# A change to a kernel

A Trainium2 kernel in Tile for eight cores. Each change is traced through the code before it is run; then its result is given, and at the end why.

## The inputs

From the reference program:

~~~python
kernel_name = 'mk_rec_standalone_d1_rec_r8_242de6'
_drawn_inputs = setup_float32
def setup_float32(seed: int=0):
    np.random.seed(seed)
    _w = jnp.asarray
    def _rec_inputs():
        import jax
        import jax.numpy as jnp
        _rk = jax.random.key(0)
        r_x = -0.000718957 + 1.00057 * jax.random.normal(jax.random.fold_in(_rk, 1), (512, 40, 32), jnp.float32)
        return r_x
    r_x = _rec_inputs()
    def _L0_rec_setup():
        import jax, jax.numpy as jnp
        import numpy as np
        B, F0, D = (256, 40, 32)
        LAYER0, LAYER1 = (128, 128)
        key = jax.random.key(0)
        k1, k2, k3 = jax.random.split(key, 3)
        x = jax.random.normal(k1, (B, F0, D), dtype=jnp.float32)
        W0 = jax.random.normal(k2, (F0, F0, LAYER0), dtype=jnp.float32) * 0.05
        b0 = jnp.zeros((LAYER0,), dtype=jnp.float32)
        W1 = jax.random.normal(k3, (F0, LAYER0 // 2, LAYER1), dtype=jnp.float32) * 0.05
        b1 = jnp.zeros((LAYER1,), dtype=jnp.float32)
        return {'x': x, 'W0': W0, 'b0': b0, 'W1': W1, 'b1': b1}
    _L0_rec_all = _L0_rec_setup()
    _L0_rec_in = {k: v for k, v in _L0_rec_all.items() if k in ('W0', 'b0', 'W1', 'b1')}
    del _L0_rec_all
    return {'r_x': r_x, 'L0_rec_W0': _L0_rec_in['W0'], 'L0_rec_b0': _L0_rec_in['b0'], 'L0_rec_W1': _L0_rec_in['W1'], 'L0_rec_b1': _L0_rec_in['b1']}
def setup_float32(seed=0):
    import zlib
    import numpy as np
    out = dict(_drawn_inputs(seed))
    spreads = {'L0_rec_b0': (0.0, 0.312), 'L0_rec_b1': (0.0, 0.1)}
    factors = {}
    for name, (base, spread) in spreads.items():
        noise = np.random.default_rng([zlib.crc32(name.encode()), seed]).standard_normal(out[name].shape)
        drawn = base * np.exp(spread * noise) if base else spread * noise
        out[name] = jnp.asarray(drawn.astype(out[name].dtype))
    for name, factor in factors.items():
        out[name] = (out[name] * factor).astype(out[name].dtype)
    return out
def setup_inputs():
    return {k: jnp.asarray(v).astype(jnp.bfloat16) for k, v in setup_float32(0).items()}
~~~

## The kernel

This version passes the check below.

~~~python
from contextlib import ExitStack
import numpy as np
import ml_dtypes
from concourse import bass, mybir
BF = mybir.dt.bfloat16
F32 = mybir.dt.float32
ACTF = mybir.ActivationFunctionType
ALU = mybir.AluOpType
AX = mybir.AxisListType
F, D, R = 40, 32, 128
NB = 64
CHUNKS = [8, 16, 16, 16, 8]
STARTS = [sum(CHUNKS[:c]) for c in range(len(CHUNKS))]
SPREAD = "PPDDD"
ORDER = """
    S:00 S:01 q:00 q:01 S:02 q:02 S:03 q:03 S:10 S:11 q:10 L0:00 L0:01 L0:02 q:11 L0:03 S:12 r0:0 S:13 q:12 h:00
    R0:0 h:01 hc:00 L0:10 q:13 S:20 hc:01 S:21 q:20 L0:11 p:00 L0:12 p:01 q:21 S:22 p:02 L0:13 q:22 p:03 L1:00 S:23
    p:04 r0:1 L1:01 q:23 R0:1 L0:20 L0:21 h:10 h:11 hc:10 L0:22 hc:11 L0:23 L1:02 r0:2 p:10 S:30 S:31 q:30 L1:03
    p:11 L1:10 q:31 p:12 L0:30 L0:31 p:13 S:32 S:33 q:32 L1:11 p:14 q:33 L0:32 R0:2 L0:33 L1:12 r0:3 p:20 L1:13 p:21
    S:40 S:41 L1:04 q:40 R0:3 q:41 L1:14 p:22 r1:0 L0:40 r1:1 L0:41 R1:0 S:42 p:23 S:43 L1:20 q:42 q:43 p:24 L0:42
    L0:43 L1:21 r0:4 p:30 L1:22 p:31 L1:30 p:32 L1:31 p:33 L1:23 p:34 L1:32 p:40 L1:24 p:41 R0:4 L1:33 r1:2 p:42
    R1:1 L1:34 R1:2 L1:40 r1:3 L1:41 R1:3 L1:42 p:43 p:44 L1:43 L1:44 r1:4 R1:4
""".split()
NT = 7
KR = 120
GD = (1, 8, 15)
GN = (7, 7, 6)
def input_shard_spec():
    return {"r_x": (("core_a", "core_b", "hbm"), None, None)}
def _pairs():
    rows = {}
    for g in range(3):
        for t in range(GN[g]):
            for p in range(39):
                rows[t, 40 * g + p] = divmod(41 * p + GD[g] + t, 40)
    for i in range(F):
        rows[6, 80 + i] = (i, i)
    assert len({frozenset(r) for r in rows.values()}) == 820
    return rows
def _consts():
    sel = np.zeros((104, 4, 128), np.float32)
    cd = np.zeros((128, NT, 56), np.float32)
    for (t, p), (i, j) in _pairs().items():
        base = 64 * (t % 2)
        sel[base + i, t // 2, p] = 1.0
        sel[base + j, t // 2, p] = 1.0
        if i == j:
            cd[p, t, 16 + i] = 2.0
        else:
            cd[p, t, 16 + i] = -1.0
            cd[p, t, 16 + j] = -1.0
    for p in range(64, 80):
        cd[p, 6, p - 64] = 1.0
    selh = np.zeros((64, 4, 128), np.float32)
    for p in range(128):
        for J in range(4):
            selh[4 * (p % 16) + J, J, p] = 1.0
    ident = np.eye(128, dtype=np.float32)
    bf = ml_dtypes.bfloat16
    return (sel.astype(bf).reshape(104, -1),
            np.concatenate([cd.reshape(128, -1), ident], 1).astype(bf),
            selh.astype(bf).reshape(64, -1))
def _ap(t, offset, dims):
    return bass.AP(tensor=t.tensor, offset=t.offset + offset, ap=[list(d) for d in dims])
def kernel(tc, ins, outs):
    nc = tc.nc
    x, w0, b0, w1, b1 = (ins[k][:] for k in ("r_x", "L0_rec_W0", "L0_rec_b0", "L0_rec_W1", "L0_rec_b1"))
    w0_rows = w0.rearrange("i j s -> (i j) s")
    out = outs[0][:, :].rearrange("(r p) f -> p r f", r=8)
    c_sel, c_rest, c_selh = _consts()
    d_sel = nc.inline_tensor(c_sel, name="c_sel")
    d_rest = nc.inline_tensor(c_rest, name="c_rest")
    d_selh = nc.inline_tensor(c_selh, name="c_selh")
    NC = len(CHUNKS)
    ncol = [nb * D for nb in CHUNKS]
    colsl = [slice(s * D, (s + nb) * D) for s, nb in zip(STARTS, CHUNKS)]
    bsl = [slice(s, s + nb) for s, nb in zip(STARTS, CHUNKS)]
    rw = lambda r: r * R
    LO = 1386
    SCR = 2360 - LO
    with (
        tc.sbuf_pool(name="const", bufs=1) as cp,
        tc.sbuf_pool(name="work", bufs=2) as wp,
        tc.tile_pool(name="scr", bufs=1, space=bass.MemoryType.DRAM) as dp,
        tc.psum_pool(name="ps_a", bufs=2) as pa,
        tc.psum_pool(name="ps_b", bufs=1) as pb,
        tc.psum_pool(name="ps_c", bufs=2) as pc,
        ExitStack() as late,
    ):
        xd = [dp.tile([F, n], BF, name=f"xd{c}") for c, n in enumerate(ncol)]
        hd = [dp.tile([64, n], BF, name=f"hd{c}") for c, n in enumerate(ncol)]
        wd = dp.tile([SCR, R], BF, name="wd")
        sel = cp.tile([104, 4, 128], BF, name="sel")
        rest = cp.tile([128, NT * 56 + 128], BF, name="rest")
        cd = rest[:, 0:NT * 56].rearrange("p (t m) -> p t m", t=NT)
        ident = rest[:, NT * 56:]
        selh = cp.tile([64, 4, 128], BF, name="selh")
        xt = [cp.tile([104, n], BF, name=f"xt{c}") for c, n in enumerate((*ncol[:3], sum(ncol[3:])))]
        wn = cp.tile([KR, NT, 128], BF, name="wn")
        wt = cp.tile([KR, NT, 128], BF, name="wt")
        v = cp.tile([KR, NT, 128], BF, name="v")
        w1s = [cp.tile([128, 4, 128], BF, name=f"w1s{i}") for i in range(5)]
        bias_b = cp.tile([128, 2], BF, name="bias_b")
        bias = cp.tile([128, 2], F32, name="bias")
        xa = [cp.tile([128, 5, n], BF, name=f"xa{c}") for c, n in enumerate(ncol)]
        ysum0 = cp.tile([128, NB], BF, name="ysum0")
        ysum1 = cp.tile([128, NB], BF, name="ysum1")
        junk = cp.tile([128, 512], BF, name="junk")
        def xcols(c):
            return (xt[c], slice(0, ncol[c])) if c < 3 else (xt[3], slice(colsl[c].start - colsl[3].start, colsl[c].stop - colsl[3].start))
        late.enter_context(tc.manual_schedule())
        def load_x(e, t, b_lo, nb, part):
            e.dma_start(out=xt[t][part:part + F, :].rearrange("p (b d) -> p b d", d=D),
                        in_=_ap(x, b_lo * F * D, [[D, F], [F * D, nb], [1, D]]))
        def load_xd(e, c):
            e.dma_start(out=xd[c][:].rearrange("i (b d) -> i b d", d=D),
                        in_=_ap(x, STARTS[c] * F * D, [[D, F], [F * D, CHUNKS[c]], [1, D]]))
        def load_xa(e, c):
            e.dma_start(out=xa[c][:].rearrange("p i n -> p (i n)"),
                        in_=xd[c][:].rearrange("(a i) n -> a (i n)", i=5)[:, None, :].to_broadcast([8, 16, 5 * ncol[c]]))
        def upper(e, g):
            e.dma_start(out=wn[40 * g:40 * g + 39, 0:GN[g], :].rearrange("p t s -> p (t s)"),
                        in_=_ap(w0, rw(GD[g]), [[rw(41), 39], [1, rw(GN[g])]]))
        def lower(e, g):
            n = 40 - GD[g] - GN[g] + 1
            e.dma_start(out=wt[40 * g:40 * g + n, 0:GN[g], :],
                        in_=_ap(w0, rw(40 * GD[g]), [[rw(41), n], [rw(40), GN[g]], [1, R]]))
        def lower_wrapped(e, g):
            n = 40 - GD[g] - GN[g] + 1
            e.dma_start(out=wt[40 * g + n:40 * g + 39, 0:GN[g], :],
                        in_=_ap(wd[:], rw(40 * GD[g] + 41 * n - LO), [[rw(41), 39 - n], [rw(40), GN[g]], [1, R]]))
        def load_w1(e, i):
            e.dma_start(out=w1s[i][:].rearrange("p j s -> p (j s)"),
                        in_=_ap(w1, rw(64 * i), [[rw(320), 8], [rw(4), 16], [1, 4 * R]]))
        sp_, ac, po = nc.sync, nc.scalar, nc.gpsimd
        nc.vector.memset(wn[:], 0.0)
        nc.vector.memset(wt[:], 0.0)
        nc.vector.memset(junk[:], 0.0)
        sp_.dma_start(out=wd[1599 - LO:SCR, :], in_=w0_rows[0:SCR - 1599 + LO, :])
        ac.dma_start(out=wd[0:1599 - LO, :], in_=w0_rows[LO:1599, :])
        load_x(sp_, 0, 0, CHUNKS[0], 0)
        ac.dma_start(out=sel[:].rearrange("p t m -> p (t m)"), in_=d_sel[:, :])
        load_x(sp_, 0, 0, CHUNKS[0], 64)
        ac.dma_start(out=rest[:], in_=d_rest[:, :])
        upper(po, 0)
        upper(po, 1)
        upper(po, 2)
        po.dma_start(out=wn[80:120, 6, :], in_=_ap(w0, 0, [[rw(41), 40], [1, R]]))
        lower(sp_, 0)
        lower(po, 1)
        lower(po, 2)
        lower_wrapped(sp_, 0)
        lower_wrapped(sp_, 1)
        lower_wrapped(sp_, 2)
        load_xd(po, 0)
        load_x(sp_, 1, STARTS[1], CHUNKS[1], 0)
        load_x(sp_, 1, STARTS[1], CHUNKS[1], 64)
        sp_.dma_start(out=selh[:].rearrange("p j m -> p (j m)"), in_=d_selh[:, :])
        with nc.allow_non_contiguous_dma(reason="biases"):
            po.dma_start(out=bias_b[:, 0:1], in_=_ap(b0, 0, [[1, 128], [1, 1]]))
        load_xa(sp_, 0)
        load_w1(po, 0)
        load_x(sp_, 2, STARTS[2], CHUNKS[2], 0)
        load_x(sp_, 2, STARTS[2], CHUNKS[2], 64)
        load_w1(sp_, 1)
        load_xd(po, 1)
        load_w1(sp_, 2)
        load_w1(po, 3)
        load_w1(sp_, 4)
        load_xd(po, 2)
        load_xa(sp_, 1)
        with nc.allow_non_contiguous_dma(reason="biases"):
            po.dma_start(out=bias_b[:, 1:2], in_=_ap(b1, 0, [[1, 128], [1, 1]]))
        load_x(sp_, 3, STARTS[3], NB - STARTS[3], 0)
        load_x(sp_, 3, STARTS[3], NB - STARTS[3], 64)
        for c in range(3, NC):
            load_xd(po, c)
        for c in range(2, NC):
            load_xa(po, c)
        z, z1, r0, h0, h1, hr, sps = {}, {}, {}, {}, {}, {}, {}
        def sums(c, k):
            if k == 0:
                z[c] = wp.tile([128, NT, ncol[c]], BF, name="z", bufs=3)
            xs, cs = xcols(c)
            sps[c, k] = pa.tile([128, 2, 512], F32, name="sp", tag="sp")
            for t in range(2 * k, min(2 * k + 2, NT)):
                base = 64 * (t % 2)
                nc.tensor.matmul(sps[c, k][:, t % 2, :ncol[c]], lhsT=sel[base:base + F, k, :],
                                 rhs=xs[base:base + F, cs], start=True, stop=True)
        def squares(c, k):
            m = min(2, NT - 2 * k)
            nc.scalar.activation(z[c][:, 2 * k:2 * k + m, :], sps[c, k][:, 0:m, :ncol[c]], ACTF.Square)
        def layer0(c, k):
            if k == 0:
                h0[c] = pb.tile([128, 512], F32, name="h0", tag="h0")
            for t in range(2 * k, min(2 * k + 2, NT)):
                nc.tensor.matmul(h0[c][:, :ncol[c]], lhsT=v[:, t, :], rhs=z[c][0:KR, t, :], start=t == 0, stop=t == NT - 1)
        def relu0(c):
            r0[c] = wp.tile([128, ncol[c]], BF, name="r0", bufs=3)
            nc.scalar.activation(r0[c][:], h0[c][:, :ncol[c]], ACTF.Relu, bias=bias[:, 0:1], scale=0.5)
        def spread_mm(c, k):
            n = ncol[c]
            if k == 0:
                hr[c] = wp.tile([128, 4, n], BF, name="hr", bufs=3)
            if c == 0:
                ps = pc.tile([128, 2, n], F32, name="sph", tag="h1")[:]
            else:
                ps = pa.tile([128, 2, 512], F32, name="sp", tag="sp")[:, :, :n]
            sps[c, "h", k] = ps
            for q in range(2):
                nc.tensor.matmul(ps[:, q, :], lhsT=selh[:, 2 * k + q, :], rhs=r0[c][0:64, :], start=True, stop=True)
        def spread_cp(c, k, e):
            (e.copy if e is nc.scalar else e.tensor_copy)(hr[c][:, 2 * k:2 * k + 2, :], sps[c, "h", k])
        def spread_dma(c):
            hr[c] = wp.tile([128, 4, ncol[c]], BF, name="hr", bufs=3)
            nc.sync.dma_start(out=hd[c][:], in_=r0[c][0:64, :])
            nc.sync.dma_start(out=hr[c][:].rearrange("p j n -> p (j n)"),
                              in_=hd[c][:].rearrange("(b j) n -> b (j n)", j=4)[None, :, :].to_broadcast([8, 16, 4 * ncol[c]]))
        def reduce_d(dst, src):
            with nc.allow_low_precision("sums are accumulated in fp32 and rounded once"):
                nc.vector.tensor_reduce(dst, src.rearrange("p (b d) -> p b d", d=D), axis=AX.X, op=ALU.add)
        def red0(c):
            reduce_d(ysum0[64:128, bsl[c]], r0[c][64:128, :])
        def product(c, i):
            n = ncol[c]
            z1[c, i] = wp.tile([128, 4, n], BF, name="z1", bufs=8)
            nc.vector.tensor_mul(z1[c, i][:], hr[c][:], xa[c][:, i, None, :].to_broadcast([128, 4, n]))
        def layer1(c, i):
            n = ncol[c]
            if i == 0:
                h1[c] = pc.tile([128, 512], F32, name="h1", tag="h1")
            for J in range(4):
                nc.tensor.matmul(h1[c][:, :n], lhsT=w1s[i][:, J, :], rhs=z1[c, i][:, J, :], start=(i, J) == (0, 0), stop=(i, J) == (4, 3))
        def relu1(c):
            r0[c, 1] = wp.tile([128, ncol[c]], BF, name="r1")
            nc.scalar.activation(r0[c, 1][:], h1[c][:, :ncol[c]], ACTF.Relu, bias=bias[:, 1:2])
        def red1(c):
            reduce_d(ysum1[:, bsl[c]], r0[c, 1][:])
        def send(lo, hi, k):
            n = hi - lo
            yp = pb.tile([n, 192], F32, name="yp", tag="misc")
            nc.tensor.matmul(yp[:, 0:64], lhsT=ysum0[64:128, lo:hi], rhs=ident[64:128, 64:128], start=True, stop=True)
            nc.tensor.matmul(yp[:, 64:192], lhsT=ysum1[:, lo:hi], rhs=ident[:, :], start=True, stop=True)
            nc.vector.tensor_copy(mine[k][:], yp[:])
            cc.remote_dma_broadcast_einops(every[k][:], mine[k][:], remote_sem=cc.sems[k], repeat="R p f -> S p R f")
        def store(lo, hi, k):
            cc.wait_inc(cc.sems[k], 16, acquire=[every[k][:]])
            nc.sync.dma_start(out=out[lo:hi], in_=every[k][:])
        warm = pb.tile([128, 512], F32, name="warm", tag="h0")
        def keep_warm(k):
            for _ in range(k):
                nc.tensor.matmul(warm[:], lhsT=junk[:, 0:128], rhs=junk[:], start=True, stop=True)
        keep_warm(6)
        dps = pb.tile([128, 128], F32, name="dps", tag="misc")
        nc.scalar.activation(junk[:, 0:1], junk[:, 1:2], ACTF.Square)
        def pair_weights():
            nc.vector.tensor_add(v[:], wn[:], wt[:])
            nc.vector.tensor_copy(bias[:, 0:1], bias_b[:, 0:1])
            for t in range(NT):
                nc.tensor.matmul(dps[64:120, :], lhsT=cd[0:KR, t, :], rhs=v[:, t, :], start=t == 0, stop=t == NT - 1)
            nc.vector.tensor_copy(v[64:120, 6, :], dps[64:120, :])
        def second_bias():
            nc.vector.tensor_copy(bias[:, 1:2], bias_b[:, 1:2])
        def start_h(c):
            relu0(c)
            if SPREAD[c] == "D":
                spread_dma(c)
        stages = {
            "S": sums, "q": squares, "L0": layer0, "r0": start_h, "h": spread_mm,
            "hc": lambda c, k: spread_cp(c, k, (nc.vector, nc.scalar)[k]),
            "p": product, "L1": layer1, "r1": relu1, "R0": red0, "R1": red1,
        }
        before = {"S:02": lambda: keep_warm(2), "L0:00": pair_weights, "r1:0": second_bias}
        last = STARTS[NC - 1]
        sent = False
        cc = None
        for n_done, item in enumerate(ORDER):
            name, at = item.split(":")
            at = [int(a) for a in at]
            if item == "p:20":
                every = [cp.tile([n, 8, 192], BF, name=f"every{n}") for n in (last, NB - last)]
                mine = [cp.tile([n, 192], BF, name=f"mine{n}") for n in (last, NB - last)]
                cc = late.enter_context(tc.collective(
                    replica_groups=[list(range(8))], shared_outs=[e[:] for e in every], sems=2))
            if item in before:
                before[item]()
            stages[name](*at)
            if not sent and name == "L1" and {f"R0:{NC - 2}", f"R1:{NC - 2}"} <= set(ORDER[:n_done]):
                send(0, last, 0)
                sent = True
        if not sent:
            send(0, last, 0)
        store(0, last, 0)
        send(last, NB, 1)
        store(last, NB, 1)
~~~

## The check

Each version is built for the chip and then run in the instruction-level simulator with its race detector on. The run must end, and the outputs must be finite and agree with the reference within bounds. A version can fail by a data race, a semaphore race, a deadlock, NaN or inf, wrong values, a read of memory that it has not written, or a refusal by the build. The simulator fills memory that was never written with NaN and refuses most reads of bytes that still belong to an earlier tile. Tile gives a tile its slot at its first write; tiles of one tag take their slots in the order in which the code first writes them, while other ready work may be reordered; a deadlock over slots is found when the kernel is built. The race detector takes semaphore waits and drains, with what follows from them, as order. Queue order serves between TensorE's matmuls and transposes, except in the row-tile case below; on another engine it does not order a compute instruction's write after an earlier compute instruction's read, whatever the distance. It also counts as data races, when nothing orders them, two engines on one PSUM bank and 32-partition quadrant, reads included; two matmuls from different row tiles of one tiling mode into one bank and quadrant; and two Pool instructions in which different Q7 cores both read or both write the same 16 partitions, the cores being counted from each operand's start partition. A wait on an engine's compute instruction covers its earlier compute instructions. Most reads of SBUF or PSUM bytes last written under another tensor's name are refused, padding included.

## Change 1, to the kernel above

~~~diff
--- before.py
+++ after.py
@@ -9,17 +9,17 @@
 AX = mybir.AxisListType
 F, D, R = 40, 32, 128
 NB = 64
-CHUNKS = [8, 16, 16, 16, 8]
+CHUNKS = [8, 8, 16, 16, 16]
 STARTS = [sum(CHUNKS[:c]) for c in range(len(CHUNKS))]
-SPREAD = "PPDDD"
+SPREAD = "PDDDD"
 ORDER = """
-    S:00 S:01 q:00 q:01 S:02 q:02 S:03 q:03 S:10 S:11 q:10 L0:00 L0:01 L0:02 q:11 L0:03 S:12 r0:0 S:13 q:12 h:00
-    R0:0 h:01 hc:00 L0:10 q:13 S:20 hc:01 S:21 q:20 L0:11 p:00 L0:12 p:01 q:21 S:22 p:02 L0:13 q:22 p:03 L1:00 S:23
-    p:04 r0:1 L1:01 q:23 R0:1 L0:20 L0:21 h:10 h:11 hc:10 L0:22 hc:11 L0:23 L1:02 r0:2 p:10 S:30 S:31 q:30 L1:03
-    p:11 L1:10 q:31 p:12 L0:30 L0:31 p:13 S:32 S:33 q:32 L1:11 p:14 q:33 L0:32 R0:2 L0:33 L1:12 r0:3 p:20 L1:13 p:21
-    S:40 S:41 L1:04 q:40 R0:3 q:41 L1:14 p:22 r1:0 L0:40 r1:1 L0:41 R1:0 S:42 p:23 S:43 L1:20 q:42 q:43 p:24 L0:42
-    L0:43 L1:21 r0:4 p:30 L1:22 p:31 L1:30 p:32 L1:31 p:33 L1:23 p:34 L1:32 p:40 L1:24 p:41 R0:4 L1:33 r1:2 p:42
-    R1:1 L1:34 R1:2 L1:40 r1:3 L1:41 R1:3 L1:42 p:43 p:44 L1:43 L1:44 r1:4 R1:4
+    S:00 S:01 q:00 q:01 S:02 q:02 S:03 q:03 S:10 S:11 q:10 L0:00 q:11 L0:01 L0:02 S:12 L0:03 q:12 S:13 q:13 r0:0
+    S:20 S:21 R0:0 q:20 h:00 L0:10 hc:002 L0:11 q:21 L0:12 L0:13 S:22 h:01 r0:1 S:23 q:22 hc:012 L0:20 R0:1 L0:21
+    q:23 p:00 L0:22 p:01 L0:23 S:30 p:02 r0:2 S:31 L1:00 p:03 q:30 p:04 L1:01 q:31 L1:02 R0:2 L0:30 S:32 S:33 p:10
+    q:32 L0:31 p:11 L1:03 q:33 p:12 L0:32 p:13 L0:33 L1:04 r0:3 p:14 S:40 r1:0 S:41 R0:3 q:40 L1:10 p:20 L1:11 q:41
+    L0:40 R1:0 S:42 p:21 S:43 q:42 L1:12 L0:41 p:22 q:43 L0:42 L0:43 p:23 L1:13 r0:4 L1:14 p:24 L1:20 r1:1 L1:21
+    p:30 L1:22 p:31 L1:30 p:32 L1:23 R1:1 p:33 L1:24 R0:4 L1:31 r1:2 p:34 L1:32 R1:2 p:40 L1:33 p:41 L1:34 L1:40
+    p:42 r1:3 L1:41 R1:3 p:43 L1:42 p:44 L1:43 L1:44 r1:4 R1:4
 """.split()
 NT = 7
 KR = 120
@@ -267,11 +267,12 @@
                 spread_dma(c)
         stages = {
             "S": sums, "q": squares, "L0": layer0, "r0": start_h, "h": spread_mm,
-            "hc": lambda c, k: spread_cp(c, k, (nc.vector, nc.scalar)[k]),
+            "hc": lambda c, k, e: spread_cp(c, k, (None, nc.scalar, nc.vector)[e]),
             "p": product, "L1": layer1, "r1": relu1, "R0": red0, "R1": red1,
         }
         before = {"S:02": lambda: keep_warm(2), "L0:00": pair_weights, "r1:0": second_bias}
         last = STARTS[NC - 1]
+        early = {f"R{q}:{c}" for c in range(NC - 1) for q in range(2)}
         sent = False
         cc = None
         for n_done, item in enumerate(ORDER):
@@ -285,7 +286,7 @@
             if item in before:
                 before[item]()
             stages[name](*at)
-            if not sent and name == "L1" and {f"R0:{NC - 2}", f"R1:{NC - 2}"} <= set(ORDER[:n_done]):
+            if not sent and name == "L1" and early <= set(ORDER[:n_done]):
                 send(0, last, 0)
                 sent = True
         if not sent:
~~~

### Trace

1. The diff, in order.
 - `CHUNKS = [8, 8, 16, 16, 16]`: STARTS becomes 0, 8, 16, 32, 48 and ncol becomes 256, 256, 512, 512, 512. It touches `xt`, `xd`, `hd`, `xa`, the work tiles, `colsl`, `bsl` and `last`.
 - `SPREAD = "PDDDD"`: chunk 1 goes from PSUM spreading to `spread_dma` (`hd[1]`, `hr[1]`).
 - `ORDER`: new; it touches tags sp, h0, h1, z, r0, r1, hr, z1.
 - `"hc"`: takes a third digit that selects the engine.
 - `early`: new set, and the send condition that uses it.

2. Shapes. `xt` has widths 256, 256, 512 and 512+512=1024, which is 4096 bytes per partition; before, it was 256+512+512+768=2048 columns, also 4096. `xa` sums to the same 2048 columns times 5. The work tags keep a maximum n of 512. SBUF does not grow.
 `load_x(sp_, 3, STARTS[3], NB - STARTS[3], 0)` loads 32 batches, so 1024 columns, matching `xt[3]`. `xcols(4)` gives columns 1536-1024=512 to 2048-1024=1024, inside it. `xcols(1)` gives `xt[1]`, 0:256, and `load_x(sp_, 1, STARTS[1], CHUNKS[1], ...)` writes 8·32=256 at both base partitions. All columns read are written.

3. `load_xd` and `load_xa` use CHUNKS and ncol throughout, so `xd[1]` is [40, 256] and `xa[1]` [128, 5, 256]. `xd[4]` is [40, 512], filled with 16 batches. At 40·32=1280 short runs in the largest `load_x`, the descriptor count is far under the 65,535 per engine that the Trainium skill (DMA: Bandwidth & Descriptors) gives for the SP and Activation queues.

4. Engine digit. `at = [int(a) for a in at]` turns `hc:002` into 0, 0, 2 and `hc:012` into 0, 1, 2. The lambda's tuple `(None, nc.scalar, nc.vector)[2]` is the vector engine, so both call `tensor_copy`, PSUM to SBUF bf16, which VectorE may do. No digit 0 occurs in ORDER, so None is never called. Every other item has the two digits or one digit of its function.

5. Spread of chunk 0. `h:00` allocates `hr[0]`, and `ps` is [128, 2, 256] fp32 = 2048 bytes, one bank. `hc:002` follows `h:00`, and `hc:012` follows `h:01`. `p:00` comes after `hc:012`, so all four J planes of `hr[0]` are written. Both matmuls use rows 0:64, so one row tile. Closed.

6. Spread of chunk 1. Is anything left that reads `sps[1, "h", k]`? No `h:1x` or `hc:1x` remains in ORDER. `r0:1` calls `start_h(1)`: relu, then `hd[1]` [64, 256] from `r0[1][0:64]`, then a broadcast of `hd` rows (b j) into 16 groups of 4·256, eight times: partition p holds rows 4(p%16)+J. That is the same map as `selh[4 * (p % 16) + J, J, p]`. The DRAM write and read are tile accesses that Tile orders. `p:10` comes after `r0:1`.

7. Tag sp, two slots. Walk: S00 S01 q00 q01 S02 q02 S03 q03 S10 S11 q10 q11 S12 q12 S13 q13 S20 S21 q20 q21 S22 S23 q22 q23 S30 S31 q30 q31 S32 S33 q32 q33 S40 S41 q40 q41 S42 S43 q42 q43. At each S at most one earlier tile lacks its written square. Does any S stand ahead of the square that frees its slot? None does. Half 0 of each tile is always written from base 0 and half 1 from base 64, each its own 2 KiB bank, so row tiles do not mix in a bank.

8. Tag h0, one slot. `warm` is last written before `S:02`. L0:10 comes after r0:0, L0:20 after r0:1, L0:30 after r0:2, L0:40 after r0:3. In each chunk the four L0 parts ascend and come before its r0 (for chunk 1: `L0:10 hc:002 L0:11 q:21 L0:12 L0:13`, then `r0:1`). Each part follows its square: L0:23 follows q:23, L0:33 follows q:33, L0:41 follows q:41, L0:43 follows q:43. `pair_weights` still precedes `L0:00`.

9. Tag h1, two slots. First writes: sph0, sph1, h1[0], h1[1], h1[2], h1[3], h1[4]. h1[0] at L1:00 needs hc:002, h1[1] at L1:10 needs hc:012, both earlier. L1:20 needs r1:0, which is before L1:10. L1:30 needs r1:1, found in `L1:20 r1:1 L1:21`. L1:40 needs r1:2, found in `L1:31 r1:2 p:34`. No cycle.
 Each group completes before its relu: L1:04 then r1:0; L1:14 then r1:1; L1:24 then r1:2; L1:34 then r1:3; L1:44 then r1:4.

10. Tag z1, eight slots. Five products are written before L1:00 to L1:02 have all been written; p:13 is the ninth and needs L1:00, already written. p:14 is the tenth, with L1:00 to L1:04 written. Later the surplus stays at four or less. Each product precedes its L1: p:24 before L1:24, p:34 before L1:34, p:42 before L1:42, p:44 before L1:44.

11. Three-slot tags. z: q:30 needs L0:03 and q:40 needs L0:13, both earlier. r0: r0:3 needs h:01 and R0:0; r0:4 needs the `hd[1]` DMA and R0:1; both earlier. hr: first writes run hc:002, r0:1, r0:2, r0:3, r0:4; r0:3 needs p:04, written before `L1:01`, and r0:4 needs p:14, written before `S:40`. Could the wait of hr[3]'s DMA on the SP queue block something p:0x needs? `xa[0]` and `xa[1]` were issued on that queue long before. r1, two slots: r1:2 needs R1:0, r1:3 needs R1:1, r1:4 needs R1:2, each written earlier. Closed.

12. Send. `last` = 48. `early` holds R0:0 to R0:3 and R1:0 to R1:3. The last in ORDER is R1:3, after L1:41; the next L1 item is L1:42, whose prefix contains all eight. `send(0, 48, 0)` reads `ysum0[64:128, 0:48]` and `ysum1[:, 0:48]`; chunks 0 to 3 write columns 0:8, 8:16, 16:32, 32:48. Nothing is unwritten. `yp` is [48, 192], 768 bytes, in the misc bank, away from the open h1[4] group. The misc slot is free since `dps` was copied.

13. Collective. `p:20` still occurs once, before the send, so `cc`, `every` and `mine` exist; `every48` and `every16` have 8·192 columns as before. `store(0, 48, 0)` and `store(48, 64, 1)` cover the 64 rows. The count in `cc.wait_inc(cc.sems[k], 16, ...)` is not computed from n in the printed lines, nor is the increment; the builder's side of it is left out. Each sem is still used by one send and one wait.

14. Final reduces. R0:4 follows r0:4 and R1:4 ends ORDER; the second send reads 48:64, which `bsl[4]` writes. `second_bias` still precedes `r1:0`. All 20 S, q and L0 items' counterparts and 25 p and L1 items are present.

15. Weighing. Every dependency, slot reuse included, points backwards in code order, widths agree, and no operand becomes illegal. The riskiest new access is the early read of `ysum0` and `ysum1` columns 0:48, closed by `early <= set(ORDER[:n_done])`; next is `hr[3]`'s reuse of the first hr slot, closed by `p:04` standing before `r0:3`. The forecast is that the version passes.

Verdict before the run: it passes the check (chance of passing: 92 in 100).

### Result

The version passed the check.

## Why change 1 passed

A near version read memory that it had not written, or went out of bounds:

~~~text
concourse.bass_interp.WorkerFailure: Worker process crashed during simulation: 1 (exit code 1), 2 (exit code 1), 3 (exit code 1), 4 (exit code 1), 5 (exit code 1), 6 (exit code 1), 7 (exit code 1), 8 (exit code 1)
Worker 1 raised RuntimeError: Attempt to read data for sbuf tensor ysum1_145 (id: 29) accessed memory that's partially uninitialized
(The other workers' errors are in this exception's `raised`, and on stderr.)
~~~

From that version to this one:

~~~diff
--- before.py
+++ after.py
@@ -14,11 +14,11 @@
 SPREAD = "PDDDD"
 ORDER = """
-    S:00 S:01 q:00 q:01 S:02 q:02 S:03 q:03 S:10 S:11 q:10 L0:00 q:11 L0:01 L0:02 L0:03 S:12 r0:0 S:13 q:13 h:00
-    R0:0 q:12 h:01 S:20 hc:001 hc:012 L0:10 q:20 L0:11 L0:12 p:00 L0:13 S:21 r0:1 p:01 S:22 q:21 L1:00 p:02 L0:20
-    R0:1 q:22 S:23 p:03 L0:21 q:23 p:04 L0:22 L0:23 S:30 r0:2 S:31 L1:01 q:30 R0:2 L1:02 q:31 L1:03 L0:30 p:10 S:32
-    p:11 S:33 q:32 L0:31 p:12 L1:04 p:13 q:33 L0:32 p:14 r1:0 L0:33 R1:0 S:40 r0:3 S:41 L1:10 q:40 R0:3 L1:11 p:20
-    q:41 L1:12 L1:13 p:21 S:42 S:43 q:42 L0:40 p:22 L0:41 q:43 L0:42 p:23 L0:43 L1:14 r0:4 L1:20 p:24 r1:1 L1:21
-    R0:4 p:30 L1:22 p:31 L1:30 p:32 L1:23 p:33 L1:31 L1:32 p:34 L1:33 p:40 L1:24 p:41 L1:34 r1:2 p:42 L1:40 r1:3
-    R1:2 R1:3 L1:41 p:43 L1:42 p:44 L1:43 R1:1 L1:44 r1:4 R1:4
+    S:00 S:01 q:00 q:01 S:02 q:02 S:03 q:03 S:10 S:11 q:10 L0:00 q:11 L0:01 L0:02 S:12 L0:03 q:12 S:13 q:13 r0:0
+    S:20 S:21 R0:0 q:20 h:00 L0:10 hc:002 L0:11 q:21 L0:12 L0:13 S:22 h:01 r0:1 S:23 q:22 hc:012 L0:20 R0:1 L0:21
+    q:23 p:00 L0:22 p:01 L0:23 S:30 p:02 r0:2 S:31 L1:00 p:03 q:30 p:04 L1:01 q:31 L1:02 R0:2 L0:30 S:32 S:33 p:10
+    q:32 L0:31 p:11 L1:03 q:33 p:12 L0:32 p:13 L0:33 L1:04 r0:3 p:14 S:40 r1:0 S:41 R0:3 q:40 L1:10 p:20 L1:11 q:41
+    L0:40 R1:0 S:42 p:21 S:43 q:42 L1:12 L0:41 p:22 q:43 L0:42 L0:43 p:23 L1:13 r0:4 L1:14 p:24 L1:20 r1:1 L1:21
+    p:30 L1:22 p:31 L1:30 p:32 L1:23 R1:1 p:33 L1:24 R0:4 L1:31 r1:2 p:34 L1:32 R1:2 p:40 L1:33 p:41 L1:34 L1:40
+    p:42 r1:3 L1:41 R1:3 p:43 L1:42 p:44 L1:43 L1:44 r1:4 R1:4
 """.split()
 NT = 7
@@ -273,4 +273,5 @@
         before = {"S:02": lambda: keep_warm(2), "L0:00": pair_weights, "r1:0": second_bias}
         last = STARTS[NC - 1]
+        early = {f"R{q}:{c}" for c in range(NC - 1) for q in range(2)}
         sent = False
         cc = None
@@ -286,5 +287,5 @@
                 before[item]()
             stages[name](*at)
-            if not sent and name == "L1" and {f"R0:{NC - 2}", f"R1:{NC - 2}"} <= set(ORDER[:n_done]):
+            if not sent and name == "L1" and early <= set(ORDER[:n_done]):
                 send(0, last, 0)
                 sent = True
~~~

The first `send(0, last, 0)` is the place where this could most easily have broken. With `last` = 48 it reads `ysum1[:, 0:48]` and `ysum0[64:128, 0:48]`, so `red0` and `red1` of chunks 0 to 3 must already stand in the code.

The line that keeps this is `early = {f"R{q}:{c}" for c in range(NC - 1) for q in range(2)}`, used in `early <= set(ORDER[:n_done])`. In this ORDER the last member is R1:3, placed after L1:41. The send therefore follows L1:42, and every column 0:48 has a writer before it.

The near version tested only `R0:3` and `R1:3`. Its ORDER ends `R1:2 R1:3 L1:41 p:43 L1:42 p:44 L1:43 R1:1 L1:44 r1:4 R1:4`. At `L1:41` both tested names are in the prefix, so the send is emitted there, before `R1:1`. Columns 8:16 of `ysum1` then have no writer, which fits the message "sbuf tensor ysum1_145 (id: 29) accessed memory that's partially uninitialized".

The rule comes from the check: most reads of memory not written are refused, and the near version's read of `ysum1` was. This ORDER places R1:1 and R1:2 before R1:3, so here the old test would also have fired only after all eight. The order and the set each suffice.

On a chip. No chip run of this version is shown, and a pass in the simulator leaves that open.

The trace in hindsight. The forecast was right. Step 12 decided it: all eight reduces precede `L1:42`, where the send is emitted.

Step 10 is false in "Later the surplus stays at four or less". The surplus is five at p:20 and reaches six at p:23, the fourteenth product, when eight L1 items up to L1:12 are written. The eight slots still hold that, since p:23 needs only L1:10, already written. Its earlier counts are right: five products come before L1:02, and p:13 is the ninth.

Step 14's "All 20 S, q and L0 items' counterparts and 25 p and L1 items are present" recounts correctly.

Step 13 left out the builder's side of the count of 16. A push adding 2 from each of eight senders gives 16, and the pass settles that doubt in the simulator.

To carry over. When an order list is rewritten around a send that covers several chunks, check that every reduce filling the sent columns stands before the item that triggers it, not only the last chunk's reduces.
